# Second pass: choice of the accumulation-opening matmuls in the three-bank paired convolution

A Trainium2 kernel in Tile, reviewed for correctness before it was run.

## The reference

~~~python
import numpy as np
import jax
import jax.numpy as jnp
def _softmax(x, axis=-1):
    return jax.nn.softmax(x, axis=axis)
def _gelu(x):
    return jax.nn.gelu(x, approximate=True)
def _silu(x):
    return jax.nn.silu(x)
def _sigmoid(x):
    return jax.nn.sigmoid(x)
def _layernorm(x, axis=-1, eps=1e-5):
    m = jnp.mean(x, axis=axis, keepdims=True)
    v = jnp.var(x, axis=axis, keepdims=True)
    return (x - m) / jnp.sqrt(v + eps)
def _scatter_add(tgt, idx, src, axis=0):
    return tgt.at[idx].add(src)
def _segment_sum(src, seg, n):
    return jax.ops.segment_sum(src, seg, n)
kernel_name = 'mk_conv_seq_d2_conv_nchw256_46142e'
def setup_inputs(seed: int = 0):
    np.random.seed(seed)
    _w = jnp.asarray
    def _rec_inputs():
        import jax
        import jax.numpy as jnp
        _gk = jax.random.key(seed)
        x = 7.22e-05 + 1 * jax.random.normal(jax.random.fold_in(_gk, 1), (8, 256, 64, 64), jnp.float32)
        return x
    x = _rec_inputs()
    def _L0_conv_setup():
        import jax, jax.numpy as jnp
        import numpy as np
        B, C, H, W = (8, 256, 64, 64)
        HEADS = 8
        R = 4
        EPS = 1e-06
        key = jax.random.key(seed)
        ks = jax.random.split(key, 6)
        s = lambda k, shape: jax.random.normal(k, shape, jnp.float32) * 0.02
        return {'x': jax.random.normal(ks[0], (B, C, H, W), jnp.float32), 'w_q': s(ks[1], (C, C)), 'w_kv': s(ks[2], (2 * C, C)), 'w_sr': s(ks[3], (C, C, R, R)), 'norm_g': jnp.ones((C,), jnp.float32), 'norm_b': jnp.zeros((C,), jnp.float32), 'w_out': s(ks[4], (C, C)), 'gamma_s': jnp.ones((1,), jnp.float32)}
    _L0_conv_all = _L0_conv_setup()
    _L0_conv_in = {k: v for k, v in _L0_conv_all.items() if k in ('w_q', 'w_kv', 'w_sr', 'norm_g', 'norm_b', 'w_out', 'gamma_s', )}
    del _L0_conv_all
    def _L1_conv_setup():
        import jax, jax.numpy as jnp
        import numpy as np
        DIM = 8
        ATT_EPS = 1e-15
        BN_EPS = 1e-06
        def _relu_linear_att(ms, H, W):
            B = ms.shape[0]
            d = DIM
            qkv = ms.reshape(B, -1, 3 * d, H * W).transpose(0, 1, 3, 2)
            q = jax.nn.relu(qkv[..., :d])
            k = jax.nn.relu(qkv[..., d:2 * d])
            v = qkv[..., 2 * d:]
            v = jnp.pad(v, ((0, 0), (0, 0), (0, 0), (0, 1)), constant_values=1.0)
            kv = jnp.einsum('bhnd,bhne->bhde', k, v)
            out = jnp.einsum('bhnd,bhde->bhne', q, kv)
            out = out[..., :-1] / (out[..., -1:] + ATT_EPS)
            return out.transpose(0, 1, 3, 2).reshape(B, -1, H, W)
        key = jax.random.key(seed)
        ks = jax.random.split(key, 6)
        B, C, H, W = (8, 256, 64, 64)
        td = 256
        return {'x': jax.random.normal(ks[0], (B, C, H, W), jnp.float32), 'w_qkv': jax.random.normal(ks[1], (3 * td, C), jnp.float32) * 0.05, 'w_dw': jax.random.normal(ks[2], (3 * td, 1, 5, 5), jnp.float32) * 0.05, 'w_pw': jax.random.normal(ks[3], (96, 8, 8), jnp.float32) * 0.05, 'w_proj': jax.random.normal(ks[4], (C, 2 * td), jnp.float32) * 0.05, 'bn_gamma': jnp.ones((C,), jnp.float32), 'bn_beta': jnp.zeros((C,), jnp.float32), 'bn_mean': jnp.zeros((C,), jnp.float32), 'bn_var': jnp.ones((C,), jnp.float32)}
    _L1_conv_all = _L1_conv_setup()
    _L1_conv_in = {k: v for k, v in _L1_conv_all.items() if k in ('w_qkv', 'w_dw', 'w_pw', 'w_proj', 'bn_gamma', 'bn_beta', 'bn_mean', 'bn_var', )}
    del _L1_conv_all
    return {
        "x": x,
        "L0_conv_w_q": _L0_conv_in["w_q"],
        "L0_conv_w_kv": _L0_conv_in["w_kv"],
        "L0_conv_w_sr": _L0_conv_in["w_sr"],
        "L0_conv_norm_g": _L0_conv_in["norm_g"],
        "L0_conv_norm_b": _L0_conv_in["norm_b"],
        "L0_conv_w_out": _L0_conv_in["w_out"],
        "L0_conv_gamma_s": _L0_conv_in["gamma_s"],
        "L1_conv_w_qkv": _L1_conv_in["w_qkv"],
        "L1_conv_w_dw": _L1_conv_in["w_dw"],
        "L1_conv_w_pw": _L1_conv_in["w_pw"],
        "L1_conv_w_proj": _L1_conv_in["w_proj"],
        "L1_conv_bn_gamma": _L1_conv_in["bn_gamma"],
        "L1_conv_bn_beta": _L1_conv_in["bn_beta"],
        "L1_conv_bn_mean": _L1_conv_in["bn_mean"],
        "L1_conv_bn_var": _L1_conv_in["bn_var"],
    }
def reference(x, L0_conv_w_q, L0_conv_w_kv, L0_conv_w_sr, L0_conv_norm_g, L0_conv_norm_b, L0_conv_w_out, L0_conv_gamma_s, L1_conv_w_qkv, L1_conv_w_dw, L1_conv_w_pw, L1_conv_w_proj, L1_conv_bn_gamma, L1_conv_bn_beta, L1_conv_bn_mean, L1_conv_bn_var):
    import jax
    import jax.numpy as jnp
    def _L0_conv_ref(x, w_q, w_kv, w_sr, norm_g, norm_b, w_out, gamma_s):
        import jax, jax.numpy as jnp
        import numpy as np
        B, C, H, W = (8, 256, 64, 64)
        HEADS = 8
        R = 4
        EPS = 1e-06
        up = x
        xr = jax.lax.conv_general_dilated(x, w_sr, window_strides=(R, R), padding='VALID', dimension_numbers=('NCHW', 'OIHW', 'NCHW'))
        mu = jnp.mean(xr, axis=1, keepdims=True)
        var = jnp.var(xr, axis=1, keepdims=True)
        xr = (xr - mu) / jnp.sqrt(var + EPS)
        xr = xr * norm_g[None, :, None, None] + norm_b[None, :, None, None]
        q = jnp.einsum('oc,bchw->bohw', w_q, up)
        kv = jnp.einsum('oc,bchw->bohw', w_kv, xr)
        k, v = jnp.split(kv, 2, axis=1)
        d = C // HEADS
        def to_tokens(t):
            b, c, hh, ww = t.shape
            return t.reshape(b, HEADS, d, hh * ww).transpose(0, 1, 3, 2)
        qh, kh, vh = (to_tokens(q), to_tokens(k), to_tokens(v))
        scale = d ** (-0.5)
        sim = jnp.einsum('bhid,bhjd->bhij', qh, kh) * scale
        attn = jax.nn.softmax(sim, axis=-1)
        out = jnp.einsum('bhij,bhjd->bhid', attn, vh)
        out = out.transpose(0, 1, 3, 2).reshape(B, C, H, W)
        out = jnp.einsum('oc,bchw->bohw', w_out, out)
        return up + gamma_s[0] * out
    def _L1_conv_ref(x, w_qkv, w_dw, w_pw, w_proj, bn_gamma, bn_beta, bn_mean, bn_var):
        import jax, jax.numpy as jnp
        import numpy as np
        DIM = 8
        ATT_EPS = 1e-15
        BN_EPS = 1e-06
        def _relu_linear_att(ms, H, W):
            B = ms.shape[0]
            d = DIM
            qkv = ms.reshape(B, -1, 3 * d, H * W).transpose(0, 1, 3, 2)
            q = jax.nn.relu(qkv[..., :d])
            k = jax.nn.relu(qkv[..., d:2 * d])
            v = qkv[..., 2 * d:]
            v = jnp.pad(v, ((0, 0), (0, 0), (0, 0), (0, 1)), constant_values=1.0)
            kv = jnp.einsum('bhnd,bhne->bhde', k, v)
            out = jnp.einsum('bhnd,bhde->bhne', q, kv)
            out = out[..., :-1] / (out[..., -1:] + ATT_EPS)
            return out.transpose(0, 1, 3, 2).reshape(B, -1, H, W)
        B, C, H, W = x.shape
        qkv = jnp.einsum('oc,bchw->bohw', w_qkv, x)
        dw = jax.lax.conv_general_dilated(qkv, w_dw, window_strides=(1, 1), padding=[(2, 2), (2, 2)], dimension_numbers=('NCHW', 'OIHW', 'NCHW'), feature_group_count=qkv.shape[1])
        G, O, I = w_pw.shape
        agg = jnp.einsum('goi,bgihw->bgohw', w_pw, dw.reshape(B, G, I, H, W)).reshape(B, G * O, H, W)
        ms = jnp.concatenate([qkv, agg], axis=1)
        att = _relu_linear_att(ms, H, W)
        p = jnp.einsum('oc,bchw->bohw', w_proj, att)
        inv = bn_gamma / jnp.sqrt(bn_var + BN_EPS)
        p = p * inv[None, :, None, None] + (bn_beta - bn_mean * inv)[None, :, None, None]
        return x + p
    def _gn(v, G=32, eps=1e-5):
        B_, C_, H_, W_ = v.shape
        g = v.reshape(B_, G, C_ // G, H_, W_)
        m = jnp.mean(g, axis=(2, 3, 4), keepdims=True)
        s = jnp.var(g, axis=(2, 3, 4), keepdims=True)
        return ((g - m) / jnp.sqrt(s + eps)).reshape(v.shape)
    def _ln_c(v, eps=1e-6):
        m = jnp.mean(v, axis=1, keepdims=True)
        s = jnp.var(v, axis=1, keepdims=True)
        return (v - m) / jnp.sqrt(s + eps)
    def _ln_t(v, eps=1e-5):
        m = jnp.mean(v, axis=-1, keepdims=True)
        s = jnp.var(v, axis=-1, keepdims=True)
        return (v - m) / jnp.sqrt(s + eps)
    def _to_tokens(v):
        B_, C_, H_, W_ = v.shape
        return v.reshape(B_, C_, H_ * W_).transpose(0, 2, 1)
    def _from_tokens(t, like):
        B_, C_, H_, W_ = like.shape
        return t.transpose(0, 2, 1).reshape(B_, C_, H_, W_)
    x = _L0_conv_ref(x, L0_conv_w_q, L0_conv_w_kv, L0_conv_w_sr, L0_conv_norm_g, L0_conv_norm_b, L0_conv_w_out, L0_conv_gamma_s)
    x = _L1_conv_ref(x, L1_conv_w_qkv, L1_conv_w_dw, L1_conv_w_pw, L1_conv_w_proj, L1_conv_bn_gamma, L1_conv_bn_beta, L1_conv_bn_mean, L1_conv_bn_var)
    return x
~~~

## The kernel before

This version read memory that it had not written, or went out of bounds:

~~~text
RuntimeError: Attempt to read data for psum tensor cv_0_0_2_16690 (id: 2308) accessed memory that's potentially conflicting with
  - kv_7_7_16598 (line 508, id: 2304)
~~~

Parts that the change does not touch are left out, as marked.

~~~python
from contextlib import ExitStack
from types import SimpleNamespace
import concourse.bass as bass
import concourse.tile as tile
from concourse import mybir
from concourse._compat import with_exitstack
from concourse.masks import make_identity
F32 = mybir.dt.float32
AF = mybir.ActivationFunctionType
ALU = mybir.AluOpType
AX = mybir.AxisListType
P = 128
C = 256
HH = WW = 64
HW = HH * WW
R = 4
NB = HH // R
NK = NB * NB
HEADS = 8
D0 = C // HEADS
D1 = 8
NH = P // D1
KS = 5
QB = 512
NG = HW // QB
LN_EPS = 1e-6
BN_EPS = 1e-6
ATT_EPS = 1e-15
E_BUFS = 12
SUM_MAX = 1e17
INVERSE_MAX = 1e25
PW = WW + KS - 1
RS = 16
NS = HH // RS
BR = QB // WW
PE_TAPS = 6
# ... lines 37 to 53 left out
):
    nc = tc.nc
    B = x.shape[0]
    const = ctx.enter_context(tc.tile_pool(name="g_const", bufs=1))
    xpool = ctx.enter_context(tc.tile_pool(name="g_xpool", bufs=2))
    one = ctx.enter_context(tc.tile_pool(name="g_one", bufs=1))
    two = ctx.enter_context(tc.tile_pool(name="g_two", bufs=2))
    psum = ctx.enter_context(tc.tile_pool(name="g_psum", bufs=1, space=bass.MemoryType.PSUM))
    def bank(name):
        return psum.tile([P, 512], F32, tag="mm", name=name, bufs=4)
    def load_x(b):
        xt = xpool.tile([P, 2, HW], F32, tag="x", name=f"x_g")
# ... lines 66 to 70 left out
    def load(src, name):
        t = const.tile(list(src.shape), F32, tag=name, name=name)
        nc.sync.dma_start(t, src)
        return t
    wsr = const.tile([P, 2, R * R, C], F32, tag="wsr", name="wsr")
# ... lines 76 to 87 left out
    ident = const.tile([P, P], F32, tag="ident", name="ident")
    make_identity(nc, ident)
    mean_w = const.tile([P, P], F32, tag="mean_w", name="mean_w")
    nc.vector.memset(mean_w, 1.0 / C)
    mhalf = const.tile([P, 2], F32, tag="mhalf", name="mhalf")
    nc.vector.memset(mhalf, -0.5)
    wbd = const.tile([P, 6, P], F32, tag="wbd", name="wbd")
# ... lines 95 to 103 left out
    wtap = const.tile([P, 2, PE_TAPS, P], F32, tag="wtap", name="wtap")
# ... lines 105 to 107 left out
    bn = const.tile([P, 3, 2], F32, tag="bn", name="bn")
# ... lines 109 to 117 left out
    def keys_values(b, xt, kk, vv):
        taps_x = xt.rearrange("p c (i r j s) -> p c i r j s", r=R, s=R, j=WW // R)
        xr = two.tile([P, 2, NK], F32, tag="e", name=f"xr_g", bufs=4)
# ... lines 121 to 142 left out
        sq = two.tile([P, 2, NK], F32, tag="e", name=f"sq_g", bufs=4)
# ... lines 144 to 156 left out
        rstd = two.tile([P, 2, 2], F32, tag="rstd", name=f"rstd_g")
        nc.vector.tensor_scalar_add(rstd[:, 0], var[:, 0:2], LN_EPS)
        nc.gpsimd.tensor_tensor(rstd[:, 1], rstd[:, 0], mhalf, ALU.pow)
        wide = two.tile([P, 2, P], F32, tag="e", name=f"wide_g", bufs=4)
# ... lines 161 to 188 left out
    def layer0(b, xt):
        kk = one.tile([P, 2, NK], F32, tag="kk", name=f"kk_g")
        vv = one.tile([P, 2, C], F32, tag="vv", name=f"vv_g")
        yield from keys_values(b, xt, kk, vv)
        def queries(g, c):
# ... lines 194 to 202 left out
            qs = two.tile([P, QB], F32, tag="q", name=f"q_g_{g}_{c}")
            nc.scalar.mul(qs, ps, D0**-0.5)
            return qs
        def scores(w):
# ... lines 207 to 209 left out
            sc = psum.tile([P, 2, NK], F32, tag="sc", name=f"sc_{u}", bufs=2)
# ... lines 211 to 215 left out
            nmax = two.tile([P, 2], F32, tag="nmax", name=f"nmax_{u}")
            nc.vector.tensor_reduce(nmax, sc, AX.X, ALU.max, negate=True)
            w["e"] = two.tile([P, 2, NK], F32, tag="e", name=f"e_{u}", bufs=4)
# ... lines 219 to 226 left out
        def turned(w):
# ... lines 228 to 232 left out
            w["et"] = two.tile([P, 2, 2, P], F32, tag="et", name=f"et_g_{u}", bufs=3)
            nc.scalar.copy(w["et"], pt)
        def valued(w):
            g, c, h, bp = w["at"]
            if h == bp == 0:
                w["group"]["av"] = psum.tile([P, 4, 4, D0], F32, tag="av", name=f"av_g_{g}_{c}")
# ... lines 239 to 248 left out
        def normed(w):
            u = f"g_{w['at'][0]}_{w['at'][1]}"
            rsum = two.tile([P, 4, 4], F32, tag="rsum", name=f"rsum_{u}")
            nc.vector.reciprocal(rsum, w["sums"])
            tok = two.tile([P, 4, 4, D0], F32, tag="tok", name=f"tok_{u}", bufs=3)
# ... lines 254 to 257 left out
        def rows_again(g, c, tok):
# ... lines 259 to 263 left out
            a = two.tile([P, QB], F32, tag="att", name=f"att_g_{g}_{c}")
# ... lines 265 to 280 left out
        for n in range(len(order) + 6):
            if n < len(order):
                g, c, h, bp = order[n]
                if n % per == 0:
                    u = f"g_{g}_{c}"
                    sums = two.tile([P, 4, 4], F32, tag="sums", name=f"sums_{u}")
                    group = {}
                work[n] = {"at": order[n], "q": q[n // per], "sums": sums, "group": group}
                scores(work[n])
                if n % per == per - 3 and n + per < len(order):
                    q[n // per + 1] = queries(*order[n + per][:2])
            if 0 <= n - 1 < len(order):
                turned(work[n - 1])
            if 0 <= n - 2 < len(order):
                valued(work[n - 2])
                if (n - 2) % per == per - 1:
                    toks[(n - 2) // per] = normed(work[n - 2])
            if n >= 4 and (n - 4) % per == per - 1:
                i = (n - 4) // per
                att[i] = rows_again(i // 2, i % 2, toks.pop(i))
            if n >= 5 and (n - 5) % (2 * per) == 2 * per - 1:
                i = (n - 5) // (2 * per)
                added(i, [att.pop(2 * i), att.pop(2 * i + 1)])
            work.pop(n - 3, None)
            yield
    def qkv_strip(b, xt, chunk, s, made):
        u = f"g_{chunk}_{s}"
        st = two.tile([P, RS + 4, PW], F32, tag="strip", name=f"strip_{u}", bufs=4)
# ... lines 309 to 336 left out
    def depthwise(st, dw, chunk, which):
        for i, tap in enumerate(which):
            src, w = tap_view(st, tap, 0, RS), wdw[:, chunk, tap : tap + 1]
            if i == 0:
                nc.vector.tensor_scalar_mul(dw, src, w)
            else:
                nc.vector.scalar_tensor_tensor(dw, src, w, dw, ALU.mult, ALU.add)
            yield
    def inside(name, st, func):
        flat = two.tile([P, RS * WW], F32, tag="flat", name=name)
# ... lines 347 to 350 left out
    def kv_sums(b, t, s, strips, dws, sums, kvm):
        if s == 0:
            sums[t] = psum.tile([P, 2, C], F32, tag="kv", name=f"kv_g_{t}")
# ... lines 354 to 357 left out
        for i in range(n_tiles):
# ... lines 359 to 369 left out
            kt = two.tile([P, 2, P], F32, tag="kt", name=f"kt_{u}")
            nc.scalar.activation(kt, pt[:, :, 0], AF.Relu)
            vt = two.tile([P, 2, P + 1], F32, tag="vt", name=f"vt_{u}")
# ... lines 373 to 375 left out
            for src in range(2):
                nc.tensor.matmul(
                    kv[:, src, : P + 1],
                    kt[:, src],
                    vt[:, src],
                    start=(s == 0 and i == 0 and src == 0),
                    stop=(s == NS - 1 and i == n_tiles - 1),
                    skip_group_check=True,
                )
        if s == NS - 1:
            for src in range(2):
                m = one.tile([P, P + NH], F32, tag=f"kvm{t}{src}", name=f"kvm_g_{t}_{src}")
# ... lines 388 to 391 left out
    def apply(b, s, xt, strips, dws, kvm):
# ... lines 393 to 410 left out
        for k in range(RS // BR):
            u = f"g_{s}_{k}"
            att = one.tile([P, 4, QB], F32, tag="att1", name=f"att1_{u}")
            tok = None
            for i in range(QB // P + 1):
                last, tok = tok, None
                if i < QB // P:
                    tok = two.tile([P, 2, 2, P], F32, tag="tok", name=f"tok1_{u}_{i}", bufs=3)
                    den = two.tile([P, 2, 2, 2, NH], F32, tag="den", name=f"den_{u}_{i}")
# ... lines 420 to 445 left out
            for oc in range(2):
# ... lines 447 to 451 left out
                y = two.tile([P, QB], F32, tag="y", name=f"y_{u}_{oc}")
# ... lines 453 to 458 left out
    def layer1(b, xt):
# ... lines 460 to 464 left out
        for n, (chunk, s, which) in enumerate(jobs):
            st = ready.pop()
            dw = two.tile([P, RS, WW], F32, tag="dw", name=f"dw_g_{chunk}_{s}", bufs=4)
            ahead = qkv_strip(b, xt, *jobs[n + 1][:2], ready) if n + 1 < len(jobs) else iter(())
            due = 0.0
            for i, _ in enumerate(depthwise(st, dw, chunk, which)):
                due += pace
                while due >= 1.0:
                    next(use, None)
                    due -= 1.0
                if i >= len(which) // 2 and i % 3 == 0:
                    next(ahead, None)
                yield
            steps(ahead)
            pair.append((st, dw))
            if len(pair) == 2:
# ... lines 481 to 483 left out
                if chunk >= 2:
                    use, pace = kv_sums(b, chunk % 2, s, strips, dws, sums, kvm), 0.5
                else:
                    use, pace = apply(b, s, xt, strips, dws, kvm), 0.5
            elif chunk >= 2:
# ... lines 489 to 499 left out
def first_pass(ctx: ExitStack, tc: tile.TileContext, a, fine, planes, x2d, kvd, wtd):
    nc = tc.nc
    B = a.x.shape[0]
    const = ctx.enter_context(tc.tile_pool(name="const", bufs=1))
    xpool = ctx.enter_context(tc.tile_pool(name="xpool", bufs=2))
    two = ctx.enter_context(tc.tile_pool(name="two", bufs=2))
    psum = ctx.enter_context(tc.tile_pool(name="psum", bufs=1, space=bass.MemoryType.PSUM))
    def bank(name):
        return psum.tile([P, 512], F32, tag="mm", name=name, bufs=5)
    def load(src, name):
        t = const.tile(list(src.shape), F32, tag=name, name=name)
# ... lines 511 to 513 left out
    def load_x(b):
        x_tiles[b] = xpool.tile([P, 2, HW], F32, tag="x", name=f"x_{b}")
# ... lines 516 to 528 left out
    ident = const.tile([P, P], F32, tag="ident", name="ident")
    make_identity(nc, ident)
    mean_w = const.tile([P, P], F32, tag="mean_w", name="mean_w")
    nc.vector.memset(mean_w, 1.0 / C)
    ones_w = const.tile([P, D0], F32, tag="ones_w", name="ones_w")
    nc.vector.memset(ones_w, 1.0)
    mhalf = const.tile([P, 2], F32, tag="mhalf", name="mhalf")
    nc.vector.memset(mhalf, -0.5)
    seen = const.tile([P, 4 * B * NG], F32, tag="seen", name="seen")
    vt = const.tile([P, 4, 2, 4, D0 + 1], F32, tag="vt", name="vt")
    nc.gpsimd.memset(vt[:, :, :, :, D0:], 1.0)
    kva = const.tile([P, 2, D0 + 1], F32, tag="kva", name="kva")
    def conv_weights():
        for j in (2, 4, 3, 5, 0, 1):
            n = 6 if j >= 2 else 4
            wd = two.tile([P, 16, 6, 16], F32, tag="wd", name=f"wd_{j}", bufs=1)
            nc.sync.dma_start(wd[:, :, :4], a.w_big[:, j].rearrange("p g (n f) -> p g n f", n=4))
            if n == 6:
                nc.vector.tensor_add(wd[:, :, 4:], wd[:, :, 0:4:2], wd[:, :, 1:4:2])
            for i in range(8):
                w = two.tile([P, 2, 6 * 16, D1], F32, tag="wb", name=f"wb_{j}_{i}", bufs=1)
# ... lines 550 to 559 left out
    def keys_values(b):
        xt = x_tiles[b]
        ln = lambda name: two.tile([P, 2, NK], F32, tag="ln", name=f"{name}_{b}", bufs=3)
        xr = ln("xr")
        ps = psum.tile([P, QB], F32, tag="sr", name=f"sr_{b}").rearrange("p (o k) -> p o k", o=2)
        taps = sorted((phase(dy, dx), dy * R + dx) for dy in range(R) for dx in range(R))
        for f, tap in taps:
            w = two.tile([P, 2, C], F32, tag="wsr", name=f"wsr_{b}_{f}", bufs=4)
            nc.sync.dma_start(w, a.w_sr[:, :, tap])
            for ci in range(2):
                for oc in range(2):
                    nc.tensor.matmul(
# ... lines 572 to 574 left out
                        start=(f == ci == oc == 0),
                        stop=(f == R * R - 1 and ci == 1),
                        skip_group_check=True,
                    )
# ... lines 579 to 599 left out
        rstd = two.tile([P, 2, 2], F32, tag="rstd", name=f"rstd_{b}")
# ... lines 601 to 614 left out
        kk = two.tile([P, 2, NK], F32, tag="kk", name=f"kk_{b}")
        vv = two.tile([P, 2, C], F32, tag="vv", name=f"vv_{b}")
# ... lines 617 to 633 left out
    def queries(b, s, c):
# ... lines 635 to 643 left out
        qs = two.tile([P, QB], F32, tag="q", name=f"q_{b}_{s}_{c}")
        nc.scalar.copy(qs, ps)
        return qs
    def scores(b, s, c, kc, qs):
# ... lines 648 to 654 left out
        for h in range(4):
            e = two.tile([P, QB], F32, tag="e", name=f"e_{b}_{s}_{c}_{kc}_{h}", bufs=E_BUFS)
# ... lines 657 to 660 left out
    def valued(b, s, c, kc, es):
        if kc == 0:
            sums["av"] = psum.tile([P, QB], F32, tag="av", name=f"av_{b}_{s}_{c}")
# ... lines 664 to 675 left out
    def counted(b, s, c, es):
        sums["den"] = psum.tile([P, QB], F32, tag="den", name=f"den_{b}_{s}_{c}")
        for h in range(4):
            nc.tensor.matmul(sums["den"][h * D0 : (h + 1) * D0], ones_w, es[h], start=True, stop=True)
    def normed(b, s, c):
        av, den = sums["av"], sums["den"]
        i = 2 * ((b * NG + s) * 2 + c)
        att = two.tile([P, QB], F32, tag="att", name=f"att_{b}_{s}_{c}", bufs=4)
        r = two.tile([P, QB], F32, tag="rden", name=f"rden_{b}_{s}_{c}")
# ... lines 685 to 699 left out
    def new_stage(b, s):
        st = two.tile([P, 6, 2, NB + 1, NB + 1], F32, tag="stage", name=f"stage_{b}_{s}")
        row, col = (0 if s // 4 else NB), (0 if s // 2 % 2 else NB)
        v = st.rearrange("p j f y x -> p (j f) y x")
        nc.gpsimd.memset(v[:, :, row], 0.0)
# ... lines 705 to 709 left out
    def qkv(b, s, st, j):
# ... lines 711 to 720 left out
        if j < 2:
            nc.scalar.copy(dst, src)
        else:
            if j == 2:
                flats[b, s] = two.tile([P, 4, QB], F32, tag="flat", name=f"flat_{b}_{s}", bufs=1)
            flat = flats[b, s][:, j - 2]
            if j % 2:
                nc.vector.tensor_copy(flat, ps)
            else:
                nc.scalar.copy(flat, ps)
            nc.vector.tensor_copy(dst, flat.rearrange("p (f y x) -> p f y x", f=2, y=NB))
        cls, al = s // 2, s % 2
        nc.sync.dma_start(
            planes[b, j].rearrange("g (k i l f) e -> g k i l (f e)", k=4, i=D1, l=2)[:, cls, :, al],
            st[:, j].rearrange("p f y x -> p (f y x)"),
        )
    kts = {}
    def turned(b, s, i):
        pt = bank(f"kvt_{b}_{s}_{i}").rearrange("p (j d) -> p j d", j=4)
        for j in range(4):
            nc.tensor.transpose(pt[:, j], flats[b, s][:, j, i * P : (i + 1) * P], ident)
        if i == 0:
            kts[b, s] = two.tile([P, 4, 2, P], F32, tag="kt", name=f"kt_{b}_{s}", bufs=1)
        nc.scalar.activation(kts[b, s][:, i], pt[:, 0:2], AF.Relu)
        nc.vector.tensor_copy(vt[:, i, :, :, :D0], pt[:, 2:4].rearrange("p t (j d) -> p t j d", j=4))
    def summed(b, s):
        kt = kts.pop((b, s))
        kv = bank(f"kv_{b}_{s}")[:, : 2 * (D0 + 1)].rearrange("p (t e) -> p t e", t=2)
        for i in range(4):
            for t in range(2):
                for j in range(4):
                    cols = slice(j * D0, (j + 1) * D0)
                    nc.tensor.matmul(
                        kv[cols, t],
                        kt[:, i, t, cols],
                        vt[:, i, t, j],
                        start=(i == t == 0),
                        stop=(i == 3),
                        skip_group_check=True,
                    )
        if s == 0:
            nc.vector.tensor_copy(kva, kv)
        else:
            nc.vector.tensor_add(kva, kva, kv)
        if s == NG - 1:
            m = two.tile([P, 2, P + NH], F32, tag="kvm", name=f"kvm_{b}", bufs=1)
            spread_sums(nc, m, msk, kva)
            nc.sync.dma_start(kvd[b], m)
    weights = conv_weights()
    for _ in keys_values(0):
        pass
    load_x(1)
    order = [(b, s, c, kc) for b in range(B) for s in range(NG) for c in range(2) for kc in range(2)]
    q, es, att, fill = {0: queries(0, 0, 0)}, {}, {}, []
    ahead = iter(())
    def after(b, s):
        def make_out(oc):
            return lambda: added(b, s, [att[b, s, 0], att[b, s, 1]], oc)
        def make_qkv(j):
            def go():
                if j == 2:
                    stages[b, s] = new_stage(b, s)
                qkv(b, s, stages[b, s], j)
            return go
        def make_turned(i):
            return lambda: turned(b, s, i)
        q, t = [make_qkv(j) for j in range(6)], [make_turned(i) for i in range(4)]
        return [
            [make_out(0), make_out(1)],
            [q[2], q[4], q[3], q[5]],
            [t[0], t[1], q[0]],
            [t[2], t[3], q[1]],
        ]
    n_all = len(order)
    for n in range(n_all + 7):
        m = n - 1
        if n < n_all:
            b, s, c, kc = order[n]
            es[n] = scores(b, s, c, kc, q[n // 2])
        if 0 <= m < n_all:
            valued(*order[m], es[m])
            if order[m][3] == 1:
                counted(*order[m][:3], es.pop(m - 1))
                es.pop(m)
                att[order[m][:3]] = normed(*order[m][:3])
        if n < n_all and kc == 1:
            joined(es[n - 1], es[n])
        if n >= 10 and (n - 10) % 4 == 0:
            summed((n - 10) // 4 // NG, (n - 10) // 4 % NG)
        if n < n_all and kc == 0 and n + 2 < n_all:
            q.pop(n // 2 - 1, None)
            q[n // 2 + 1] = queries(*order[n + 2][:3])
        if n >= 6 and (n - 6) % 4 == 0 and (n - 6) // 4 < B * NG:
            fill += after((n - 6) // 4 // NG, (n - 6) // 4 % NG)
        next(weights, None)
        if n < n_all:
            b, at = n // 32, n % 32
            if b + 1 < B:
                if at == 10 and b > 0:
                    load_x(b + 1)
                if at == 12:
                    ahead = keys_values(b + 1)
                if 12 <= at < 20:
                    next(ahead)
                    next(ahead)
                elif at >= 20:
                    next(ahead, None)
        if fill:
            for f in fill.pop(0):
                f()
    for _ in weights:
        pass
    both = const.tile([P, 2], F32, tag="both", name="both")
    nc.vector.tensor_reduce(both, seen.rearrange("p (n k) -> p k n", k=2), AX.X, ALU.add)
    total = bank("total")[:, :2]
    nc.tensor.matmul(total, mean_w, both, start=True, stop=True)
    fits = const.tile([P, 4], F32, tag="fits", name="fits")
    nc.vector.tensor_scalar(fits[:, 0:1], total[:, 0:1], SUM_MAX / C, None, ALU.is_le)
    nc.vector.tensor_scalar(fits[:, 1:2], total[:, 1:2], INVERSE_MAX / C, None, ALU.is_le)
    nc.vector.tensor_mul(fits[:, 2:3], fits[:, 0:1], fits[:, 1:2])
    nc.vector.tensor_copy(fine, fits[:, 2:3])
def spread_sums(nc, m, msk, kva):
    for t in range(m.shape[1]):
        nc.vector.tensor_tensor(
            m[:, t, :P].rearrange("p (j e) -> p j e", e=D0),
            msk.rearrange("p (j e) -> p j e", e=D0),
            kva[:, t : t + 1, :D0].to_broadcast([P, 4, D0]),
            ALU.mult,
        )
        nc.vector.tensor_scalar_mul(m[:, t, P:], msk[:, ::D1], kva[:, t, D0:])
@with_exitstack
def second_pass(ctx: ExitStack, tc: tile.TileContext, a, planes, wtd, repd):
    nc = tc.nc
    B = a.x.shape[0]
    const = ctx.enter_context(tc.tile_pool(name="const2", bufs=1))
    two = ctx.enter_context(tc.tile_pool(name="two2", bufs=2))
    psum = ctx.enter_context(tc.tile_pool(name="psum2", bufs=1, space=bass.MemoryType.PSUM))
    def bank(name):
        return psum.tile([P, 512], F32, tag="mm", name=name, bufs=7)
    units = [(t, k, b) for t in range(2) for k in range(4) for b in range(B)]
    wt, data, cells = {}, {}, {}
    def load_weights(u, src):
        t, k, b = units[u]
        w = two.tile([P, 4, 6 * P], F32, tag="w", name=f"w_{t}_{k}_{src}", bufs=4)
        nc.sync.dma_start(w, wtd[2 + 2 * src + t][:, 4 * k : 4 * k + 4])
        wt[t, k, src] = w
    def load_data(u, src):
        t, k, b = units[u]
        d = two.tile([P, 4, (NB + 1) ** 2], F32, tag="d", name=f"d_{u}_{src}", bufs=6)
        nc.sync.dma_start(d, planes[b, 2 + 2 * src + t][4 * k : 4 * k + 4].rearrange("g p e -> p g e"))
        data[u, src] = d.rearrange("p g (y x) -> p g y x", x=NB + 1)
    def paired(u, src):
        d = data.pop((u, src))
        c = two.tile([P, 3, 4, (NB + 1) * NB // 2], F32, tag="c", name=f"c_{u}_{src}", bufs=3)
        v = c.rearrange("p n g (y x) -> p n g y x", x=NB // 2)
        d0, d1, d2 = (d[:, :, :, i : i + NB - 1 : 2] for i in range(3))
        nc.vector.tensor_sub(v[:, 0], d0, d1)
        nc.vector.tensor_sub(v[:, 1], d2, d1)
        nc.gpsimd.tensor_copy(v[:, 2], d1)
        cells[u, src] = c
    for src in range(2):
        load_weights(0, src)
        load_data(0, src)
    msk = const.tile([P, D0], F32, tag="msk", name="msk")
    nc.sync.dma_start(msk, a.mask4)
    rep_w = const.tile([P, P], F32, tag="rep_w", name="rep_w")
    nc.sync.dma_start(rep_w, a.replicate)
    vts = []
    for i in range(2):
        vts.append(const.tile([P, 2, 16, D0 + 1], F32, tag=f"vt{i}", name=f"vt{i}"))
        nc.gpsimd.memset(vts[i][:, :, :, D0:], 1.0)
    load_data(1, 0)
    load_data(1, 1)
    made, state = {}, {}
    def convolve(u, src):
        t, k, b = units[u]
        c, w = cells.pop((u, src)), wt[t, k, src]
        ps = [bank(f"cv_{u}_{src}_{i}") for i in range(3)]
        for g in range(4):
            for slot in range(3):
                for whole in (True, False):
                    for r in range(2):
                        i, da = (slot + r) % 3, r if whole else 1 - r
                        n = 2 * da + i if i < 2 else 4 + da
                        lo, width = (0, P) if whole else (64 * da, 64)
                        first = whole and g == 0 and r == (1 if i == 1 else 0)
                        for m in range(2):
                            at = da * (NB // 2) + 64 * m
                            nc.tensor.matmul(
                                ps[i][64 * m : 64 * m + 64, g * P + lo : g * P + lo + width],
                                c[64 * r : 64 * r + 64, i, g, at : at + 64],
                                w[64 * r : 64 * r + 64, g, n * P + lo : n * P + lo + width],
                                start=first,
                                stop=(g == 3 and not whole),
                                skip_group_check=True,
                            )
        both = two.tile([P, QB], F32, tag="both", name=f"both_{u}_{src}")
        nc.scalar.copy(both, ps[2])
        if src == 0:
            made[u] = (two.tile([P, 2, 16, D0], F32, tag="kt", name=f"kt_{u}"), vts[u % 2])
        split = lambda ap: ap.rearrange("p (g f o) -> p g f o", g=4, f=16)
        for i in range(2):
            dst = made[u][src][:, i, :, :D0].rearrange("p f (g o) -> p g f o", g=4)
            if src == 0:
                s = two.tile([P, QB], F32, tag="s", name=f"s_{u}_{i}", bufs=3)
                nc.vector.tensor_add(s, ps[i], both)
                nc.scalar.activation(dst, split(s), AF.Relu)
            else:
                nc.vector.tensor_add(dst, split(ps[i]), split(both))
    def summed(u):
        kt, vt = made.pop(u)
        kv = psum.tile([P, QB], F32, tag="kv", name=f"kv_{u}")[:, : D0 + 1]
        for i in range(32):
            cols = slice(i % 4 * D0, (i % 4 + 1) * D0)
            nc.tensor.matmul(
                kv[cols], kt[:, i // 16, i % 16], vt[:, i // 16, i % 16], start=(i < 4), stop=(i >= 28)
            )
        m = two.tile([P, D0 + 4], F32, tag="m", name=f"m_{u}")
        nc.vector.tensor_mul(m[:, :D0], msk, kv[:, :D0])
        nc.vector.tensor_scalar_mul(m[:, D0:], msk[:, ::D1], kv[:, D0:])
        state["m"] = (u, m)
    def replicated():
        u, m = state.pop("m")
        t, k, b = units[u]
        ps = bank(f"rep_{u}")[:, : D0 + 4]
        nc.tensor.matmul(ps, rep_w, m, start=True, stop=True)
        r = two.tile([P, D0 + 4], F32, tag="rep", name=f"rep_{u}")
        nc.scalar.copy(r, ps)
        nc.sync.dma_start(repd[b, t][k], r)
    paired(0, 0)
    paired(0, 1)
    for u in range(len(units)):
        for src in range(2):
            convolve(u, src)
            if u + 2 < len(units):
                load_data(u + 2, src)
            if u + 1 < len(units):
                paired(u + 1, src)
            if units[u][2] == 4 and u + 8 < len(units):
                load_weights(u + 4, src)
            if u > 0:
                if src == 0:
                    summed(u - 1)
                else:
                    replicated()
    summed(len(units) - 1)
    replicated()
@with_exitstack
def third_pass(ctx: ExitStack, tc: tile.TileContext, a, planes, x2d, kvd, wtd, repd, out):
    nc = tc.nc
    B = a.x.shape[0]
    const = ctx.enter_context(tc.tile_pool(name="const3", bufs=1))
    two = ctx.enter_context(tc.tile_pool(name="two3", bufs=2))
    psum = ctx.enter_context(tc.tile_pool(name="psum3", bufs=1, space=bass.MemoryType.PSUM))
    def bank(name):
        return psum.tile([P, 512], F32, tag="mm", name=name, bufs=8)
    wt, data, reps, kvms = {}, {}, {}, {}
    units = [(b, half) for b in range(B) for half in range(2)]
    def load_data(u, i):
        b, half = units[u]
        t, k = i // 4, i % 4
        d = two.tile([P, 4, 9 * (NB + 1)], F32, tag="d", name=f"d_{b}_{half}_{t}_{k}", bufs=5)
        at = 8 * (NB + 1) * half
        nc.sync.dma_start(
            d, planes[b, t][4 * k : 4 * k + 4, :, at : at + 9 * (NB + 1)].rearrange("g p e -> p g e")
        )
        data[u, i] = d.rearrange("p g (y x) -> p g y x", x=NB + 1)
    def load_sums(b):
        kvms[b] = two.tile([P, 2, P + NH], F32, tag="kvm", name=f"kvm_{b}")
        nc.sync.dma_start(kvms[b], kvd[b])
        reps[b] = two.tile([P, 2, 4, D0 + 4], F32, tag="reps", name=f"reps_{b}")
        for t in range(2):
            nc.sync.dma_start(reps[b][:, t], repd[b, t].rearrange("k p n -> p k n"))
    for i in range(8):
        if i < 4:
            load_data(0, i)
        w = const.tile([P, 4, 512], F32, tag=f"w{i}", name=f"w{i}")
        nc.sync.dma_start(w, wtd[i // 4][:, 4 * (i % 4) : 4 * (i % 4) + 4])
        wt[i] = w
        if i == 0:
            load_sums(0)
            pix = const.tile([P, 16], F32, tag="pix", name="pix")
            nc.sync.dma_start(pix, a.pixel)
    vec = const.tile([P, 6, 2], F32, tag="vec", name="vec")
    nc.sync.dma_start(vec, a.vecs)
    wproj = const.tile([P, 4, C], F32, tag="wproj", name="wproj")
    nc.sync.dma_start(wproj, a.w_proj)
    ident = const.tile([P, P], F32, tag="ident", name="ident")
    make_identity(nc, ident)
    mhalf = const.tile([P, 2], F32, tag="mhalf", name="mhalf")
    nc.vector.memset(mhalf, -0.5)
    bn = const.tile([P, 3, 2], F32, tag="bn", name="bn")
    inv, shift = bn[:, 0], bn[:, 1]
    nc.vector.tensor_scalar_add(bn[:, 2], vec[:, 5], BN_EPS)
    nc.gpsimd.tensor_tensor(inv, bn[:, 2], mhalf, ALU.pow)
    nc.vector.tensor_mul(inv, inv, vec[:, 2])
    nc.vector.tensor_mul(shift, vec[:, 4], inv)
    nc.vector.tensor_sub(shift, vec[:, 3], shift)
    toks = {}
    def scaled(u):
        b, half = units[u]
        tok = two.tile([P, 16, 2, P], F32, tag="tok", name=f"tok_{b}_{half}")
        toks[u] = tok
        def convolved(i):
            t, k = i // 4, i % 4
            d = data.pop((u, i))
            ps = bank(f"cv_{b}_{half}_{i}")
            for g in range(4):
                for n in range(4):
                    da, db = n // 2, n % 2
                    nc.tensor.matmul(
                        ps[:, g * P : (g + 1) * P].rearrange("p (y x) -> p y x", x=NB),
                        wt[i][:, g, n * P : (n + 1) * P],
                        d[:, g, da : da + 8, db : db + NB],
                        start=(n == 0),
                        stop=(n == 3),
                    )
                if g < 3:
                    yield
            q = two.tile([P, 4, P], F32, tag="qg", name=f"qg_{b}_{half}_{i}", bufs=3)
            nc.scalar.activation(q, ps.rearrange("p (g n) -> p g n", g=4), AF.Relu)
            bd = two.tile([P, 4, P + 16], F32, tag="bd", name=f"bd_{b}_{half}_{i}", bufs=3)
            rep = reps[b][:, t, k]
            nc.gpsimd.tensor_tensor(
                bd[:, :, :P].rearrange("p h (f e) -> p h f e", e=D1),
                rep[:, :D0]
                .rearrange("p (h e) -> p h e", e=D1)
                .unsqueeze(2)
                .to_broadcast([P, 4, 16, D1]),
                pix.unsqueeze(1).unsqueeze(3).to_broadcast([P, 4, 16, D1]),
                ALU.mult,
            )
            nc.gpsimd.tensor_tensor(
                bd[:, :, P:],
                rep[:, D0:].unsqueeze(2).to_broadcast([P, 4, 16]),
                pix.unsqueeze(1).to_broadcast([P, 4, 16]),
                ALU.mult,
            )
            return q, bd
        def applied(i, q, bd):
            t, k = i // 4, i % 4
            den = two.tile([P, 2, 4, 16], F32, tag="deng", name=f"deng_{b}_{half}_{i}")
            pns = []
            for j in range(2):
                pn = bank(f"ng_{b}_{half}_{i}_{j}").rearrange("p (h n) -> p h n", h=2)
                for h in range(2):
                    nc.tensor.matmul(
                        pn[:, h, : P + 16], q[:, 2 * j + h], bd[:, 2 * j + h], start=True, stop=True
                    )
                nc.vector.tensor_scalar_add(den[:, 0, 2 * j : 2 * j + 2], pn[:, :, P : P + 16], ATT_EPS)
                pns.append(pn)
            nc.vector.reciprocal(den[:, 1], den[:, 0])
            for j in range(2):
                h0 = 4 * k + 2 * j
                nc.vector.tensor_tensor(
                    tok[:, :, t, D1 * h0 : D1 * (h0 + 2)].rearrange("p f (h e) -> p h f e", e=D1),
                    pns[j][:, :, :P].rearrange("p h (f e) -> p h f e", e=D1),
                    den[:, 1, 2 * j : 2 * j + 2].unsqueeze(3).to_broadcast([P, 2, 16, D1]),
                    ALU.mult,
                )
        last = None
        for i in range(8):
            now = yield from convolved(i)
            if i + 4 < 8:
                load_data(u, i + 4)
            elif u + 1 < len(units):
                load_data(u + 1, i - 4)
            if last is not None:
                applied(i - 1, *last)
            last = now
            yield
        applied(7, *last)
        yield
    def projected(u):
# ... lines 1095 to 1098 left out
        y = two.tile([P, 2, HW // 2], F32, tag="y", name=f"y_{b}_{half}", bufs=1)
        yv = y.rearrange("p c (y a i x b j) -> p c a b i j y x", y=8, a=2, i=2, x=NB, b=2, j=2)
        def loads(cls):
            raw = two.tile([P, 2, 4, 8 * (NB + 1)], F32, tag="raw", name=f"raw_{b}_{half}_{cls}")
# ... lines 1103 to 1110 left out
            xs = two.tile([P, 2, 4, P], F32, tag="xs", name=f"xs_{b}_{half}_{cls}")
# ... lines 1112 to 1119 left out
        def flat(cls, raw):
            q = two.tile([P, 2, 4, P], F32, tag="q", name=f"q_{b}_{half}_{cls}")
# ... lines 1122 to 1130 left out
        def applied(cls, f, q):
            u = f"{b}_{half}_{cls}_{f}"
            den = two.tile([P, 2, 2, NH], F32, tag="den", name=f"den_{u}")
# ... lines 1134 to 1138 left out
            tr = two.tile([P, 2, P], F32, tag="tokr", name=f"tokr_{u}", bufs=3)
# ... lines 1140 to 1152 left out
        def proj(cls, att, xs, oc):
# ... lines 1154 to 1163 left out
            z = two.tile([P, 4, P], F32, tag="z", name=f"z_{u}")
# ... lines 1165 to 1184 left out
        for cls in range(4):
            att = two.tile([P, 4, 4, P], F32, tag="att", name=f"att_{b}_{half}_{cls}")
            for f in range(4):
# ... lines 1188 to 1195 left out
                last = (cls, f, tr, att)
                if f == 0 and cls > 0:
                    p, xs = cls - 1, got.pop(cls - 1)[1]
                    jobs = [lambda p=p, xs=xs, att=was, oc=oc: proj(p, att, xs, oc) for oc in range(2)]
                if f == 1 and cls < 3:
                    got[cls + 1] = loads(cls + 1)
                if f == 2 and cls < 3:
                    flats[cls + 1] = flat(cls + 1, got[cls + 1][0])
            was = att
# ... lines 1205 to 1229 left out
def kernel_body(ctx: ExitStack, tc: tile.TileContext, a, out):
    nc = tc.nc
    B = a.x.shape[0]
    flag = ctx.enter_context(tc.tile_pool(name="flag", bufs=1))
    fine = flag.tile([P, 1], mybir.dt.int32, tag="fine", name="fine")
    dram = ctx.enter_context(tc.tile_pool(name="dram", bufs=1, space=bass.MemoryType.DRAM))
    def scratch(name, shape):
        return dram.tile(shape, F32, tag=name, name=name)
# ... lines 1238 to 1240 left out
    repd = {(b, t): scratch(f"rep_{b}_{t}", [4, P, D0 + 4]) for b in range(B) for t in range(2)}
    wtd = [scratch(f"wt_{j}", [P, 16, (4 if j < 2 else 6) * P]) for j in range(6)]
    first_pass(tc, a, fine, planes, x2d, kvd, wtd)
    second_pass(tc, a, planes, wtd, repd)
# ... lines 1245 to 1251 left out
def _conv(np, w_dw):
    w = np.zeros((4, D1, 4, 6, NH, 4, R * R), np.float32)
    w_dw = w_dw.reshape(6, NH, D1, KS, KS)
    def place(big, small, d):
        return 4 * d + (small if big else 2 + small)
    for k in range(4):
        for f in range(4):
            for n in range(4):
                for dy in range(R):
                    for dx in range(R):
                        ty = place(k // 2, f // 2, n // 2) - dy
                        tx = place(k % 2, f % 2, n % 2) - dx
                        if 0 <= ty < KS and 0 <= tx < KS:
                            w[k, :, f, :, :, n, phase(dy, dx)] = w_dw[:, :, :, ty, tx].transpose(2, 0, 1)
    return w.reshape(P, 6, NH, 4 * R * R)
def _layout(np, a):
# ... lines 1268 to 1285 left out
    return {
# ... lines 1287 to 1301 left out
        "mask4": np.tile(np.kron(np.eye(4, dtype=np.float32), np.ones((D1, D1), np.float32)), (4, 1)),
        "replicate": np.tile(np.eye(D1, dtype=np.float32), (NH, R * R)),
        "pixel": np.kron(np.eye(R * R, dtype=np.float32), np.ones((D1, 1), np.float32)),
    }
def build(arrays, out_shape):
    import concourse.bacc as _bacc
    nc = _bacc.Bacc("TRN2", target_bir_lowering=False, num_devices=1, dynamic_dma_scratch_size=1024)
    args = {
        n: nc.dram_tensor(f"in_{n}_dram", a.shape, mybir.dt.from_np(a.dtype), kind="ExternalInput").ap()
        for n, a in arrays.items()
    }
    out = nc.dram_tensor("out_0_dram", out_shape, F32, kind="ExternalOutput").ap()
# ... lines 1314 to 1324 left out
~~~

## The change

The second pass convolves the k and v planes with a two-output fast form. It keeps three product sums in the PSUM banks `ps[0]`, `ps[1]` and `ps[2]`, and rotates the banks against the two 64-row halves of the array so that neighbouring matmuls use different banks. Each bank is opened once, by the first full-width matmul that reaches it, and everything after that accumulates. The change sets the opening row half for each bank to match the order in which the `slot` loop visits it.

~~~diff
--- before.py
+++ after.py
@@ -902,9 +902,9 @@
                     for r in range(2):
                         i, da = (slot + r) % 3, r if whole else 1 - r
                         n = 2 * da + i if i < 2 else 4 + da
                         lo, width = (0, P) if whole else (64 * da, 64)
-                        first = whole and g == 0 and r == (1 if i == 1 else 0)
+                        first = whole and g == 0 and r == (0 if i == 0 else 1)
                         for m in range(2):
                             at = da * (NB // 2) + 64 * m
                             nc.tensor.matmul(
                                 ps[i][64 * m : 64 * m + 64, g * P + lo : g * P + lo + width],
~~~

## The check

The check is the build for the chip, then a run in the instruction-level simulator with its race detector on. The run must end, and the outputs must be finite and agree with the reference within bounds. The ways it can end:

A. it passes
B. a data race: two accesses to the same memory (SBUF, PSUM or DRAM) that nothing orders, a PSUM bank conflict among them
C. a semaphore race: a wait that different increments can meet, or an increment or clear that is not ordered with a wait and can change what the wait sees
D. deadlock or hang: instructions wait on each other for ever, whether the build finds the cycle, the simulator stops, or the run times out
E. NaN or inf turns up in an output or on the way
F. wrong values: finite, but they differ from the reference by more than the check allows
G. a read of memory that was never written or still holds another tile's data, or an access out of bounds
H. the build refuses the kernel: no space, an operand or instruction that the hardware rules do not allow, or a check of the builder such as low-precision accumulation
I. the chip stops the program with an error

## The review, before the run

**Opening flags (the changed line).** With `i = (slot + r) % 3`, the visits at g=0 run as follows.
- Slot 0: r=0 reaches bank 0 and r=1 reaches bank 1.
- Slot 1: r=0 reaches bank 1 and r=1 reaches bank 2.
- Slot 2: r=0 reaches bank 2 and r=1 reaches bank 0.

The first visits are therefore bank 0 by r=0, bank 1 by r=1 and bank 2 by r=1. The old test gave r=0 for bank 2, which is slot 2. The slot 1 matmuls then accumulated into bytes still owned by `kv_7_7`, which is exactly the reported read of `cv_0_0_2`. The new `r == (0 if i == 0 else 1)` matches all three first visits. Each (i, r) pair occurs in one slot only, so each bank opens once per half `m`.

**Columns not covered by the opening matmul.** The opener writes columns 0..127 of a 512-column bank. The Trainium skill's PSUM page says that an opening matmul clears the written-bits over the whole 2 KiB bank on the quadrants it writes. `m=0` covers partitions 0..63 and `m=1` covers 64..127, so all four quadrants are cleared. For g=1..3, `whole=True` precedes `whole=False` in every slot. The first write is therefore 128 wide onto clear bits, and the 64-wide matmul adds to it. First-pass `summed` uses the same idiom with `start=(i == t == 0)` on recycled `mm` banks, and that ran.

**Stop flags.** `stop=(g == 3 and not whole)` also fires mid-group, for example on bank 0 at slot 0. The checks are skipped with `skip_group_check=True`, and the last matmul on every bank carries a stop.

**Row tiles on one bank.** Slot 0 ends on bank 1 with r=1, and slot 1 starts on bank 1 with r=0. The skill's PSUM page warns that different row tiles writing one bank and quadrant can collide. The earlier run executed this adjacency before it reached the bank 2 fault and raised nothing there. This is still the least comfortable spot in the loop on real silicon.

**Algebra.** Cells are d0−d1, d2−d1 and d1, and weights 4 and 5 are the sums `0:4:2` + `1:4:2`. Even output is W0(d0−d1) + (W0+W1)d1, and odd output is W1(d2−d1) + the same term. That equals the two-tap sums. The index `n = 2 * da + i if i < 2 else 4 + da` agrees.

**Half-width taps.** From `place`, k//2=0 with da=1 gives positions 6 and 7, which are legal only for dy 2 and 3. k//2=1 with da=0 gives 0 and 1, legal only for dy 0 and 1. With phases ordered by dy//2 first, as the `cls = s // 2` storage implies, these are columns 64..127 and 0..63. That matches `lo = 64 * da`.

**Bounds.** `at + 64` reaches 8+64+64 = 136, the size of the last axis of `c`. The weight end is 5·128+128 = 768. The `d` slices give 8 elements each, up to index 16 of 17.

**Slots.** PSUM is 7 + 1 = 8 banks. Six `cv` banks and one `rep` bank fit in `mm`. Weights have 4 buffers for two live and two ahead. Cells have 3 and data has 6, both enough for the look-ahead. The change moves only a flag, so allocation stays as it was when the build succeeded.

**Readers.** `nc.scalar.copy(both, ps[2])` and the vector adds read fully written banks, with one PSUM tensor each. Tile orders them after the matmuls.

**k/v sums.** `summed` opens each of four quadrants with `i < 4` and gives each eight tiles. `replicate` then adds the quadrants, and `mask4` removes cross-head terms.

**Least trusted.** Everything after the first `convolve` was never reached by the failed run: the rest of the second pass and all of the third. The hidden `phase` and weight-spreading lines decide whether the half-width columns are right. The relu attention ratio is also sensitive where q is near zero, but the q convolution is direct, not paired.

Chances: A 78%, B 4%, C 1%, D 2%, E 2%, F 8%, G 3%, H 1%, I 1%.

Forecast: A

## The result

The version failed with a data race.

~~~text
PsumBankConflict: PSUM bank conflict (core 0): PE WRITE(cv_0_0_1_16689) and the earlier PE WRITE(cv_0_0_1_16689) both use PSUM bank 6, partitions 0-31, and nothing orders them: the earlier instruction is PE instruction #7560 and engine PE is only synchronized with PE instructions through #7553. PSUM collision: two Tensor Engine matmuls from different row tiles (stationary operands at SBUF partitions 64 and 0, tiling mode 64x64) write the same PSUM bank quadrant (partitions 0-63 and 0-63) without ordering. The PE array runs different row tiles of one tiling mode concurrently; on trn2 this is NRT error 1004 (PSUM_COLLISION) at 4 or more fp32 columns per matmul and silently wrong sums at 1-2 columns. Order the two with a semaphore wait, or put them on different banks. (neuron-cc's scheduler fences such pairs, in a pass concourse does not run; Tile serializes the accesses to each PSUM bank.)
Prior Instruction I-16697 :  PE Matmult out=[dt.float32@cv_0_0_1_16689_set:[[512, 64], [1, 64]]] in=[dt.float32@w_0_0_0_16660_set+196736:[[3072, 64], [1, 64]], dt.float32@c_0_0_16680_set+104992:[[1632, 64], [1, 64]]] start_tensor_calc=False stop_tensor_calc=False tile_size=(64, 64) tile_position=(64, 0) 
Current Instruction I-16699 :  PE Matmult out=[dt.float32@cv_0_0_1_16689_set:[[512, 64], [1, 128]]] in=[dt.float32@w_0_0_0_16660_set+128:[[3072, 64], [1, 128]], dt.float32@c_0_0_16680_set+544:[[1632, 64], [1, 64]]] start_tensor_calc=False stop_tensor_calc=False tile_size=(64, 64) tile_position=(0, 0) 
~~~

## The repair

A later version passed the same check. Against the failing version:

~~~diff
--- before.py
+++ after.py
@@ -850,19 +850,19 @@
         nc.vector.tensor_scalar_mul(m[:, t, P:], msk[:, ::D1], kva[:, t, D0:])
 @with_exitstack
 def second_pass(ctx: ExitStack, tc: tile.TileContext, a, planes, wtd, repd):
     nc = tc.nc
     B = a.x.shape[0]
     const = ctx.enter_context(tc.tile_pool(name="const2", bufs=1))
     two = ctx.enter_context(tc.tile_pool(name="two2", bufs=2))
     psum = ctx.enter_context(tc.tile_pool(name="psum2", bufs=1, space=bass.MemoryType.PSUM))
     def bank(name):
-        return psum.tile([P, 512], F32, tag="mm", name=name, bufs=7)
+        return psum.tile([P, 512], F32, tag="mm", name=name, bufs=6)
     units = [(t, k, b) for t in range(2) for k in range(4) for b in range(B)]
     wt, data, cells = {}, {}, {}
     def load_weights(u, src):
         t, k, b = units[u]
         w = two.tile([P, 4, 6 * P], F32, tag="w", name=f"w_{t}_{k}_{src}", bufs=4)
         nc.sync.dma_start(w, wtd[2 + 2 * src + t][:, 4 * k : 4 * k + 4])
         wt[t, k, src] = w
     def load_data(u, src):
         t, k, b = units[u]
@@ -885,92 +885,113 @@
     nc.sync.dma_start(msk, a.mask4)
     rep_w = const.tile([P, P], F32, tag="rep_w", name="rep_w")
     nc.sync.dma_start(rep_w, a.replicate)
     vts = []
     for i in range(2):
         vts.append(const.tile([P, 2, 16, D0 + 1], F32, tag=f"vt{i}", name=f"vt{i}"))
         nc.gpsimd.memset(vts[i][:, :, :, D0:], 1.0)
     load_data(1, 0)
     load_data(1, 1)
-    made, state = {}, {}
-    def convolve(u, src):
+    made = {}
+    def convolve(u):
         t, k, b = units[u]
-        c, w = cells.pop((u, src)), wt[t, k, src]
-        ps = [bank(f"cv_{u}_{src}_{i}") for i in range(3)]
-        for g in range(4):
-            for slot in range(3):
+        c = [cells.pop((u, src)) for src in range(2)]
+        banks = {}
+        for step in range(6):
+            now = []
+            for r in range(2):
+                src, i = (step // 3 + r) % 2, 2 - step % 3
+                if step < 3:
+                    banks[src, i] = bank(f"cv_{u}_{src}_{i}")
+                now.append((r, src, i))
+            for g in range(4):
                 for whole in (True, False):
-                    for r in range(2):
-                        i, da = (slot + r) % 3, r if whole else 1 - r
+                    for r, src, i in now:
+                        da = r if whole else 1 - r
                         n = 2 * da + i if i < 2 else 4 + da
                         lo, width = (0, P) if whole else (64 * da, 64)
-                        first = whole and g == 0 and r == (0 if i == 0 else 1)
                         for m in range(2):
                             at = da * (NB // 2) + 64 * m
                             nc.tensor.matmul(
-                                ps[i][64 * m : 64 * m + 64, g * P + lo : g * P + lo + width],
-                                c[64 * r : 64 * r + 64, i, g, at : at + 64],
-                                w[64 * r : 64 * r + 64, g, n * P + lo : n * P + lo + width],
-                                start=first,
-                                stop=(g == 3 and not whole),
+                                banks[src, i][64 * m : 64 * m + 64, g * P + lo : g * P + lo + width],
+                                c[src][64 * r : 64 * r + 64, i, g, at : at + 64],
+                                wt[t, k, src][64 * r : 64 * r + 64, g, n * P + lo : n * P + lo + width],
+                                start=(step < 3 and g == 0 and whole),
+                                stop=(step >= 3 and g == 3 and not whole),
                                 skip_group_check=True,
                             )
-        both = two.tile([P, QB], F32, tag="both", name=f"both_{u}_{src}")
-        nc.scalar.copy(both, ps[2])
-        if src == 0:
-            made[u] = (two.tile([P, 2, 16, D0], F32, tag="kt", name=f"kt_{u}"), vts[u % 2])
+            if step < 3:
+                for r, src, i in now:
+                    mark = two.tile([P, 2], F32, tag="mark", name=f"mark_{u}_{src}_{i}")
+                    at = 64 * (1 - r)
+                    nc.scalar.copy(mark, banks[src, i][:, at : at + 3 * P + 1 : 3 * P])
+            yield
+        kt = two.tile([P, 2, 16, D0], F32, tag="kt", name=f"kt_{u}")
+        made[u] = (kt, vts[u % 2])
         split = lambda ap: ap.rearrange("p (g f o) -> p g f o", g=4, f=16)
-        for i in range(2):
-            dst = made[u][src][:, i, :, :D0].rearrange("p f (g o) -> p g f o", g=4)
-            if src == 0:
-                s = two.tile([P, QB], F32, tag="s", name=f"s_{u}_{i}", bufs=3)
-                nc.vector.tensor_add(s, ps[i], both)
-                nc.scalar.activation(dst, split(s), AF.Relu)
-            else:
-                nc.vector.tensor_add(dst, split(ps[i]), split(both))
+        both = []
+        for src in range(2):
+            both.append(two.tile([P, QB], F32, tag="both", name=f"both_{u}_{src}", bufs=4))
+            nc.scalar.copy(both[src], banks[src, 2])
+        for i in (1, 0):
+            for src in range(2):
+                dst = made[u][src][:, i, :, :D0].rearrange("p f (g o) -> p g f o", g=4)
+                if src == 0:
+                    s = two.tile([P, QB], F32, tag="s", name=f"s_{u}_{i}", bufs=3)
+                    nc.vector.tensor_add(s, banks[src, i], both[src])
+                    nc.scalar.activation(dst, split(s), AF.Relu)
+                else:
+                    nc.vector.tensor_add(dst, split(banks[src, i]), split(both[src]))
+        yield
     def summed(u):
         kt, vt = made.pop(u)
-        kv = psum.tile([P, QB], F32, tag="kv", name=f"kv_{u}")[:, : D0 + 1]
+        kv = psum.tile([P, QB], F32, tag="kv", name=f"kv_{u}", bufs=2)[:, : D0 + 1]
         for i in range(32):
             cols = slice(i % 4 * D0, (i % 4 + 1) * D0)
             nc.tensor.matmul(
                 kv[cols], kt[:, i // 16, i % 16], vt[:, i // 16, i % 16], start=(i < 4), stop=(i >= 28)
             )
         m = two.tile([P, D0 + 4], F32, tag="m", name=f"m_{u}")
         nc.vector.tensor_mul(m[:, :D0], msk, kv[:, :D0])
         nc.vector.tensor_scalar_mul(m[:, D0:], msk[:, ::D1], kv[:, D0:])
-        state["m"] = (u, m)
-    def replicated():
-        u, m = state.pop("m")
+        return m
+    def replicated(u, m):
         t, k, b = units[u]
-        ps = bank(f"rep_{u}")[:, : D0 + 4]
-        nc.tensor.matmul(ps, rep_w, m, start=True, stop=True)
+        ps = psum.tile([P, QB], F32, tag="kv", name=f"rep_{u}", bufs=2)[:, : D0 + 4]
+        for j in range(4):
+            cols = slice(j * D0, (j + 1) * D0)
+            nc.tensor.matmul(ps[cols], rep_w[:, cols], m, start=True, stop=True)
         r = two.tile([P, D0 + 4], F32, tag="rep", name=f"rep_{u}")
         nc.scalar.copy(r, ps)
         nc.sync.dma_start(repd[b, t][k], r)
     paired(0, 0)
     paired(0, 1)
-    for u in range(len(units)):
-        for src in range(2):
-            convolve(u, src)
-            if u + 2 < len(units):
-                load_data(u + 2, src)
-            if u + 1 < len(units):
-                paired(u + 1, src)
-            if units[u][2] == 4 and u + 8 < len(units):
-                load_weights(u + 4, src)
-            if u > 0:
-                if src == 0:
-                    summed(u - 1)
-                else:
-                    replicated()
-    summed(len(units) - 1)
-    replicated()
+    sums = {}
+    for u in range(len(units) + 2):
+        if u < len(units):
+            for src in range(2):
+                if u + 2 < len(units):
+                    load_data(u + 2, src)
+                if units[u][2] == 4 and u + 8 < len(units):
+                    load_weights(u + 4, src)
+            steps = convolve(u)
+            for step in range(3):
+                next(steps)
+        if u > 1:
+            replicated(u - 2, sums.pop(u - 2))
+        if 0 < u <= len(units):
+            sums[u - 1] = summed(u - 1)
+        if u < len(units):
+            for _ in steps:
+                pass
+            for src in range(2):
+                if u + 1 < len(units):
+                    paired(u + 1, src)
 @with_exitstack
 def third_pass(ctx: ExitStack, tc: tile.TileContext, a, planes, x2d, kvd, wtd, repd, out):
     nc = tc.nc
     B = a.x.shape[0]
     const = ctx.enter_context(tc.tile_pool(name="const3", bufs=1))
     two = ctx.enter_context(tc.tile_pool(name="two3", bufs=2))
     psum = ctx.enter_context(tc.tile_pool(name="psum3", bufs=1, space=bass.MemoryType.PSUM))
     def bank(name):
         return psum.tile([P, 512], F32, tag="mm", name=name, bufs=8)
~~~

## Which parts matter

Each of these was run through the same check:

- only the part of the repair at lines 859 to 859 (from `return psum.tile([P, 512], F32, tag="mm", name=name, bufs=7)`) of the failing version: failed with a data race, as before
- the repair without its part at lines 859 to 859 (from `return psum.tile([P, 512], F32, tag="mm", name=name, bufs=7)`) of the failing version: was refused by the build ("ValueError: Not enough space for pool "psum2" with 18 kb per partition, max_allocated=0 in MemoryType.PSUM. There was 8 banks left /   Pool allocated at kernel.py:857 /   line 1342, in kernel: nc = build(arrays, arrays["x"].shape)")

## Why

The fault is in lines that the change does not touch. `convolve` gives row half `r` the operands `c[64 * r : 64 * r + 64, ...]` and `w[64 * r : 64 * r + 64, ...]`, so `r` selects the row tile. The bank is `i = (slot + r) % 3`.

Inside one slot the two halves use different banks. At the slot boundary they do not:
- Slot 0 uses bank 0 with r=0 and bank 1 with r=1.
- Slot 1 uses bank 1 with r=0 and bank 2 with r=1.
- Slot 2 uses bank 2 with r=0 and bank 0 with r=1, and slot 0 of the next `g` starts on bank 0 with r=0.

Every boundary therefore hands a bank directly from row tile 64 to row tile 0. Twelve slots per call give eleven such boundaries.

The message names the first one, in `cv_0_0_1` (u=0, src=0, i=1). The prior matmul is 64 wide at tile_position (64, 0). Its weight offset is 196736 = 64·3072 + 1·128, so n=1, and its cell offset is 104992 = 64·1632 + 544, so i=1 and `at`=0. That is g=0, slot 0, `whole=False`, r=1, m=0, the seventh matmul of the nest. The current one is 128 wide at (0, 0), with weight offset 128 and cell offset 544. That is slot 1, `whole=True`, r=0, m=0, the ninth.

Both write partitions 0 to 63 of one bank. No other engine touches the bank between them, so no wait stands there. The message adds that Tile serializes the accesses to each PSUM bank, but between these two writes of one engine the run found no such wait. PE is "only synchronized with PE instructions through #7553". If slot 0's matmuls are numbered consecutively, that is the one just before the nest.

The changed `first` only moves the opening flag. By the visit table it is right for all three banks. This run does not show that, because in code order the conflict comes before the first bank 2 matmul. The version before had the same boundary but reported a different fault.

The repair replaces the rotation:
- `src, i = (step // 3 + r) % 2, 2 - step % 3` keeps the two row halves on different `src`, hence on different banks, for a whole step.
- `banks[src, i]` makes six banks, and each changes row half once, three steps later.
- Before that change, `nc.scalar.copy(mark, banks[src, i][:, at : at + 3 * P + 1 : 3 * P])` makes ScalarE read the bank after PE wrote it, and the next PE write must wait for that read. The otherwise unused `mark` supplies the missing wait through a second engine.

This is a cure and does not merely silence the checker: row tiles in flight together use separate banks, and each handover has a wait. That account rests on the code and on the message's own advice. The repair without `mark` was not run.

The runs of parts place line 859. `bufs=6` alone failed with the same kind of fault. The rest of the repair without it was refused for space, since 7 + 2 = 9 banks exceed 8. So it is bookkeeping for the two `kv` banks.

The opening flag becomes `step < 3 and g == 0 and whole`, which follows from the new order. No run isolates the four-column-block `replicated`, `both` with `bufs=4`, or the later calls of `paired` and `replicated`. Which of them are needed is not settled. It is also not settled why the earlier version reported its read fault and not this one.

## On a chip

It could do harm: the Trainium skill's page "PSUM — Partial Sum Buffer" reports as measured that two TensorE writes from different row tiles of one tiling mode into one bank and quadrant raise error 1004 at four or more fp32 columns. These writes are 64 and 128 columns wide. This kernel itself was not run on a chip.

## The review in hindsight

The review found the place and then closed it wrongly. It wrote "Slot 0 ends on bank 1 with r=1, and slot 1 starts on bank 1 with r=0" and cited the rule that such row tiles can collide. It then dismissed the risk with "The earlier run executed this adjacency before it reached the bank 2 fault and raised nothing there", and gave B 4%, keeping its unease for real silicon.

That step took silence from a run that stopped on another fault as evidence of order. Nothing printed shows in which order the read check and the bank check report, or that the bank check had covered those matmuls.

The code, read with the rule that the review cited, points to the conflict. The two matmuls differ in `64 * r`, share `64 * m` and `ps[1]`, and no ScalarE or VectorE access to `ps` occurs before the copy after the nest. Only program order on PE stands between them. The intent's claim that "neighbouring matmuls use different banks" also fails on the review's own visit list.

The visit table for `first` was right, and so was the bank count of 8. "Everything after the first `convolve`" was the wrong place for the least trust, since the fault is inside that call.

## What to carry to other kernels

When matmuls with K below 128 are spread over row halves, list (row tile, bank, partitions) in issue order and check every loop boundary, not only the pairs inside one trip. Program order on TensorE did not count as ordering between row tiles in this check. Use separate banks, or a wait or an explicit drain before a bank quadrant changes row half in one tiling mode; here the wait came from a read by another engine that waits for the earlier write and that the later write waits for. A run that stopped on one fault does not clear another hazard in the same loop.
